# A change to a kernel

A Trainium2 kernel in raw Bass. Each change is traced through the code before it is run; then its result is given, and at the end why.

## The inputs

From the reference program:

~~~python
kernel_name = 'mk_adaln_d2_jaxref_r8_3477c4'
~~~

The reference program's inputs, by name, type and shape:

~~~text
L0_attn_x: float32 [8, 512, 128]
L0_attn_Wq: float32 [128, 128]
L0_attn_bq: float32 [128]
L0_attn_Wk: float32 [128, 128]
L0_attn_bk: float32 [128]
L0_attn_Wv: float32 [128, 128]
L0_attn_bv: float32 [128]
L0_attn_Wo: float32 [128, 128]
L0_attn_bo: float32 [128]
L0_attn_conv_w: float32 [8, 1, 3]
L0_attn_conv_b: float32 [8]
L0_ffn_g1: float32 [128]
L0_ffn_be1: float32 [128]
L0_ffn_mix_w: float32 [128, 128]
L0_ffn_mix_b: float32 [128]
L0_ffn_g2: float32 [128]
L0_ffn_be2: float32 [128]
L0_ffn_router_w: float32 [128, 8]
L0_ffn_w1: float32 [8, 128, 512]
L0_ffn_b1: float32 [8, 512]
L0_ffn_w2: float32 [8, 512, 128]
L0_ffn_b2: float32 [8, 128]
L0_c: float32 [8, 128]
L0_wmod: float32 [128, 768]
L1_attn_in_proj_w: float32 [512, 128]
L1_attn_conv_w: float32 [256, 1, 4]
L1_attn_conv_b: float32 [256]
L1_attn_x_proj_w: float32 [288, 256]
L1_attn_dt_proj_w: float32 [256, 256]
L1_attn_dt_proj_b: float32 [256]
L1_attn_A_log: float32 [256, 16]
L1_attn_D: float32 [256]
L1_attn_out_proj_w: float32 [128, 256]
L1_ffn_router_w: float32 [128, 8]
L1_ffn_router_b: float32 [8]
L1_ffn_w_c_fc: float32 [8, 128, 512]
L1_ffn_b_c_fc: float32 [8, 1, 512]
L1_ffn_w_gate: float32 [8, 128, 512]
L1_ffn_b_gate: float32 [8, 1, 512]
L1_ffn_w_c_proj: float32 [8, 512, 128]
L1_ffn_b_c_proj: float32 [8, 1, 128]
L1_c: float32 [8, 128]
L1_wmod: float32 [128, 768]
~~~

## The kernel

This version passes the check below. Parts that the changes do not touch are left out, as marked.

~~~python
from contextlib import ExitStack
import numpy as np
import concourse.bass as bass
from concourse import mybir
from concourse.alu_op_type import AluOpType as ALU
F32, BF16, F16, I32, U32 = mybir.dt.float32, mybir.dt.bfloat16, mybir.dt.float16, mybir.dt.int32, mybir.dt.uint32
ACT = mybir.ActivationFunctionType
AX = mybir.AxisListType
B, S, D = 8, 512, 128
P = 128
NT = S // P
HEADS, HD = 8, 16
# ... lines 13 to 15 left out
E, F = 8, 512
FC = F // P
DI, NS = 256, 16
DC = DI // P
CAP = int(1.2 * 2 * S // E)
SLOTS = E * CAP
# ... lines 22 to 76 left out
    def up(self, ins):
        ins.then_inc(self.sem, self.unit)
        self.fresh.append(self)
        return ins
    def reached(self, end):
        self.when.append(end + self.lags[len(self.when) % len(self.lags)])
    def at(self, b, i=0):
        assert b * self.per + i >= 0
        return self.sem, (b * self.per + i + 1) * self.unit
# ... lines 86 to 93 left out
    def up(self, ins):
        ins.then_inc(self.sem, 1)
        self.n += 1
        return self.n
# ... lines 98 to 102 left out
def emit(nc, ctx, A, out):
    sb = lambda name, shape, dt=F32: ctx.enter_context(nc.sbuf_tensor(name, shape, dt))
# ... lines 105 to 128 left out
    EARLY = (("Wq", [P, P]), ("Wk", [P, P]), ("Wv", [P, P]), ("WoA", [P, P]), ("WoB", [P, P]), ("Wo", [P, P]),
             ("bq", [P, 1]), ("bk", [P, 1]), ("bv", [P, 1]), ("bo", [P, 1]), ("attn_cb", [P, 1]), ("attn_cw", [P, 3]),
             ("cT", [P, 2, B]), ("A_log", [P, DC, NS]))
    LATER = (("mix_w", [P, P]), ("g1", [P, 1]), ("be1", [P, 1]), ("g2", [P, 1]), ("be2", [P, 1]), ("mix_b", [P, 1]),
             ("router0", [P, E]), ("router1", [P, E]), ("router1_b", [P, E]), ("b1T", [P, E * FC]), ("bfcT", [P, E * FC]),
             ("bgT", [P, E * FC]), ("b2", [E, D]), ("bproj", [E, D]), ("in_projT", [P, 2 * DI]), ("m_cw", [P, DC, 4]),
             ("m_cb", [P, DC]), ("m_D", [P, DC]), ("x_projT", [P, DC, DI + 6 * NS]), ("dt_projT", [P, DC, DI]),
             ("dt_b", [P, DC]), ("out_projT", [P, DC, D]))
    wts = {n: sb("w_" + n, shape) for n, shape in EARLY + LATER}
# ... lines 138 to 140 left out
    modT = [sb(f"modT{l}", [P, B, 6]) for l in range(2)]
    stA = sb("stA", [P, B, 6]); sgn = sb("sgn", [P, B, 6])
    gbo = sb("gbo", [P, B]); bo2 = sb("bo2", [P, 1])
    gbh = sb("gbh", [P, B]); gbb = sb("gbb", [P, B, E])
    wiped, turnedP, gbs = sig("wiped", 5, 16), sig("turnedP", 3), sig("gbs", 4)
    Aneg = sb("Aneg", [P, DC, NS])
    WF = [sb(f"WF_{s}", [P, F]) for s in range(2)]; WG = [sb(f"WG_{s}", [P, F]) for s in range(2)]
    WP = [sb(f"WP_{s}", [P, FC, D]) for s in range(2)]
    W1, W2 = WF, WP
# ... lines 150 to 155 left out
    def sp_up_weights(m):
        layer, e = m // E % 2, m % E
        if m >= 2 * E * B:
            return
        for t, name in (((W1, "w1"),), ((WF, "wfc"), (WG, "wgate")))[layer]:
            upw[e % 2].up(sp.dma_start(t[e % 2][:], A[name][e]))
    def sp_down_weights(m):
        layer, e = m // E % 2, m % E
        if m >= 2 * E * B:
# ... lines 165 to 178 left out
    att, rest = Space("att", 1), Space("rest", 5)
# ... lines 180 to 232 left out
    sil2, gat2, hfc2, hg2 = (sb(n, [P, 2, S]) for n in ("sil", "gat", "hfc", "hg"))
    sil, gat, hfc, hg = ([t[:, u] for u in range(2)] for t in (sil2, gat2, hfc2, hg2))
# ... lines 235 to 237 left out
    CT = rest.c[0][0:E]
    cols = sb("cols", [P, 4, DC, S])
    cpart = sb("cpart", [3 * 32, S], BF16); cmid = sb("cmid", [3 * 32, S], BF16)
    cres = sb("cres", [3 * 32, S])
    oh12 = sb("oh12", [P, PICKS, E], BF16)
    at_f = sb("at_f", [P, PICKS, E]); beyond = sb("beyond", [P, PICKS], I32)
    slot, goes = sb("slot", [P, PICKS], U32), sb("goes", [P, PICKS], U32)
    flat = lambda t: t[:].rearrange("p u t -> p (u t)")
    room = cols[:].rearrange("p n c t -> p (n c t)")
    tokT, resT = room[:, 0:CHUNKS * P], room[:, 2 * CHUNKS * P:3 * CHUNKS * P]
    rowsS = room[:, CHUNKS * P:2 * CHUNKS * P].rearrange("p (c d) -> p c d", d=D)
    back = room[:, 0:PICKS * P].rearrange("p (m d) -> p m d", d=D)
# ... lines 250 to 256 stand in the diff
    rowsBC = rest.hT[0:2 * NS]
    ccs = [sb(f"ccs{i}", [P, S]) for i in range(3)]
    spreadsBC = nc.dram_tensor("spreads", (2 * NS, S), F32, kind="Internal").ap()
    dA, dBx, hc = (rest.bank[0], rest.bank[3], rest.bank[1]), gat + [rest.c[0][:], rest.c[1][:]], hg
    turned_back, added, out1 = sig("turned_back", 4), sig("added", 2), sig("out1", NT)
    mix_ps, mixd, lg_ps, expl, expld = sig("mix_ps"), sig("mixd"), sig("lg_ps", 2), sig("expl", 2), sig("expld", 2)
    chosenT, chosenT_ps, ct_ready, stack_ps, stacks = sig("chosenT"), sig("chosenT_ps"), sig("ct_ready"), sig("stack_ps", 2), sig("stacks")
    spread0, cb0, up0, gated, weighed0, down0 = sig("spread0", E), sig("cb0", E), sig("up0", E * FC), sig("gated", E * FC), sig("weighed0", E * FC), sig("down0", E * FC)
    y0, out0 = sig("y0"), sig("out0", 2)
    proj_in, split_in, conved, xed = sig("proj_in", 4), sig("split_in", 4), sig("conved", 2), sig("xed", 2)
    dt_ps = sig("dt_ps", 2)
    soft, softe, logged, stepped, zeroed = sig("soft"), sig("softe"), sig("logged"), sig("stepped"), sig("zeroed")
# ... lines 269 to 273 left out
    up1, kept1, joined = (sig(n, E * FC) for n in ("up1", "kept1", "joined"))
    tanhs, doubled, down1, resd = (sig(n, E) for n in ("tanhs", "doubled", "down1", "resd"))
    res_ps, res_rows, stored, fetched = sig("res_ps", 3), sig("res_rows", 3), sig("stored", 1, 16, 2.9), sig("fetched", PICKS, 16, 1.6)
    def sp_setup():
        for n, _ in EARLY:
            loaded.up(sp.dma_start(wts[n][:], A[n]))
        loaded.up(sp.dma_start(wmod, A["wmod"].rearrange("l p n -> p l n")))
        xin[0].up(sp.dma_start(xr[0][:], A["x"][0].rearrange("(j p) d -> p j d", p=P)))
        for n, _ in LATER:
            late.up(sp.dma_start(wts[n][:], A[n]))
# ... lines 284 to 292 left out
        built.up(pool.affine_select(out=ident[:], in_=ident[:], compare_op=ALU.not_equal, fill=1.0, base=0,
                                    pattern=[[-1, P]], channel_multiplier=1))
# ... lines 295 to 297 left out
        built.up(pool.affine_select(out=ob, in_=ob, compare_op=ALU.is_ge, fill=0.0, base=0,
                                    pattern=[[-HD, HEADS], [0, HD]], channel_multiplier=1)); pool.wait_ge(*built.at(0, 4))
        built.up(pool.affine_select(out=ob, in_=ob, compare_op=ALU.is_ge, fill=0.0, base=HD - 1,
                                    pattern=[[HD, HEADS], [0, HD]], channel_multiplier=-1))
# ... lines 302 to 304 left out
        built.up(pool.affine_select(out=minus_big[:], in_=minus_big[:], compare_op=ALU.not_equal, fill=-BIG, base=0,
                                    pattern=[[-1, P]], channel_multiplier=1))
# ... lines 307 to 315 left out
        built.up(pool.affine_select(out=upto[:], in_=upto[:], compare_op=ALU.is_ge, fill=0.0, base=0,
                                    pattern=[[1, P]], channel_multiplier=-1))
# ... lines 318 to 326 left out
    def act_setup():
        act.wait_ge(*loaded.all(0))
        siluc.up(act.activation(wts["cT"][:], wts["cT"][:], ACT.Silu))
        siluc.up(act.activation(Aneg[:], wts["A_log"][:], ACT.Exp))
    def pe_setup():
        pe.wait_ge(*loaded.all(0))
        pe.wait_ge(*siluc.at(0, 0))
        for l in range(2):
            for j in range(6):
                mm = pe.matmul(att.bank[l][:, j * B:(j + 1) * B], wmod[:, l, j * P:(j + 1) * P], wts["cT"][:, l, :], start=True, stop=True)
            modp.up(mm)
        bop.up(pe.matmul(att.bank[3][:, 0:1], wts["Wo"][:], wts["bv"][:], start=True, stop=True))
    def dve_setup():
        for n in range(8 * FULL):
            cleared.up(dve.memset(places[:, n:n + 1], float(n + 1)))
        for e in range(E):
            cleared.up(dve.memset(iota_rev[:, :, e:e + 1], float(E - e)))
            cleared.up(dve.memset(base[:, :, e:e + 1], float(CAP * e - 1)))
# ... lines 345 to 348 left out
        ready.up(dve.tensor_scalar(wts["bq"][:], wts["bq"][:], SCALE, None, ALU.mult))
        for l in range(2):
            dve.wait_ge(*modp.at(0, l))
            od.up(dve.tensor_copy(modT[l][:], att.bank[l][:, 0:6 * B].rearrange("p (j b) -> p b j", b=B))); od.settle()
# ... lines 353 to 363 left out
        od.up(dve.tensor_tensor(bo2[:], att.bank[3][:, 0:1], wts["bo"][:], ALU.add)); od.settle()
        ready.up(dve.tensor_scalar(gbo[:], modT[0][:, :, 2], bo2[:], None, ALU.mult))
    def pe_late():
        turnedP.up(pe.transpose(rest.bank[0][:, 0:E], wts["bproj"][:], ident[0:E, 0:E]))
        for k in range(DC):
            for m in range(DC):
                mm = pe.transpose(in_tiles(rest.bank[1])[:, DC * k + m, :], wts["x_projT"][:, k, m * P:(m + 1) * P], ident[:])
# ... lines 371 to 374 left out
        for k in range(DC):
            for m in range(DC):
                mm = pe.matmul(rest.bank[2][:, k * DI:(k + 1) * DI], in_tiles(rest.c[0])[:, DC * k + m, :], wts["dt_projT"][:, m, :],
# ... lines 378 to 380 left out
    def dve_late():
        gbs.up(dve.tensor_scalar(gbh[:], modT[1][:, :, 5], 0.5, None, ALU.mult))
        dve.wait_ge(*turnedP.at(0))
        gbs.up(dve.tensor_tensor(gbb[:], modT[1][:, :, 5:6].broadcast_to([P, B, E]),
                                 rest.bank[0][:, 0:E].rearrange("p (a e) -> p a e", a=1).broadcast_to([P, B, E]), ALU.mult))
# ... lines 386 to 392 left out
        gbs.up(dve.tensor_copy(wts["x_projT"][:, :, 0:DI], rest.bank[2][:].rearrange("p (k m) -> p k m", k=DC)))
# ... lines 394 to 399 left out
    def pe_norm(w, b, k, bank, whole=False):
        for j in range(NT):
            n = k * NT + (NT - 1 if whole else j)
            yield w.normal.at(b, n)
            pe.wait_ge(*w.normal.at(b, n))
            mm = pe.transpose(in_tiles(bank)[:, j, :], w.nrm[:, j, :], ident[:])
        w.turned.up(mm)
        yield 1.32
    def act_norm(w, b, k, bank, scale, shift, dst):
        yield w.turned.at(b, k)
        act.wait_ge(*w.turned.at(b, k))
        w.normed.up(act.activation(dst[:], bank[:], ACT.Identity, bias=shift, scale=scale))
        yield 0.81
# ... lines 413 to 423 stand in the diff
        yield w.rooted.at(b, k)
        dve.wait_ge(*w.rooted.at(b, k))
# ... lines 426 to 432 stand in the diff
        w.rooted.up(pool.tensor_tensor(w.rstd[:], w.vpe[:], halfs[:, 0:NT], ALU.pow))
        yield 1.06
    def dve_split(src, dst, res, last):
        od.up(dve.tensor_copy(dst[:, 0, :], src)); od.settle()
        od.up(dve.tensor_tensor(res, src, dst[:, 0, :], ALU.subtract)); od.settle()
        od.up(dve.tensor_copy(dst[:, 1, :], res)); od.settle()
        last.up(dve.tensor_tensor(dst[:, 2, :], res, dst[:, 1, :], ALU.subtract))
    def sp_bounce(b, n, src, k):
        yield splitted.at(b, k)
        sp.wait_ge(*splitted.at(b, k))
        for a in range(3):
            bounced.up(sp.dma_start(A["bounce"][n, a].rearrange("d (h t) -> h d t", h=HEADS), src[:, a, :]))
# ... lines 445 to 476 left out
    def pe_prepare(b):
        bk = prepare_banks(b)
# ... lines 479 to 484 left out
        k_ps.up(pe.matmul(bk[0][:], wts["Wk"][:], att.hT[:], start=True, stop=True))
# ... lines 486 to 489 left out
        q_ps.up(pe.matmul(bk[1][:], wts["Wq"][:], att.hT[:], start=True, stop=True))
# ... lines 491 to 530 left out
    def pe_values(b):
        bank = prepare_banks(b)[2]
        for j in range(NT):
            mm = pe.matmul(bank[:, j * P:(j + 1) * P], att.hT[:, j * P:(j + 1) * P], wts["Wv"][:], start=True, stop=True)
# ... lines 535 to 537 left out
        bank = prepare_banks(b)[0]
# ... lines 539 to 542 left out
    def act_prepare(b):
        bk, mod = prepare_banks(b), modT[0][:, b]
# ... lines 545 to 550 left out
        kt.up(act.activation(KT[:], bk[0][:], ACT.Identity, bias=wts["bk"][:]))
        yield 0.73
        yield q_ps.at(b)
        act.wait_ge(*q_ps.at(b))
        qt.up(act.activation(QT[:], bk[1][:], ACT.Identity, bias=wts["bq"][:], scale=SCALE))
        yield 0.73
        yield kturned.at(b)
        act.wait_ge(*kturned.at(b))
        krows.up(act.activation(att.nrm[:], in_tiles(bk[0]), ACT.Copy))
        yield 0.63
    def pool_prepare(b):
        yield from pool_norm(att, b, 0)
# ... lines 563 to 569 stand in the diff
        if b:
            yield counted.at(b - 1)
            dve.wait_ge(*counted.at(b - 1))
        yield from dve_norm(att, b, 0, xr[b % 3])
    def dve_values(b):
        bank = prepare_banks(b)[2]
        yield v_ps.at(b)
        dve.wait_ge(*v_ps.at(b))
        for j in range(NT):
            vkept.up(dve.tensor_copy(Vp[:, j, :, 0:HD], bank[:, j * P:(j + 1) * P].rearrange("p (h d) -> p h d", d=HD)))
            yield 0.26
    def dve_prepare(b):
        bk, (c0, c1, c2) = prepare_banks(b), att.c
        yield kt.at(b)
        dve.wait_ge(*kt.at(b))
        od.up(dve.tensor_reduce(km[:], KT[:], AX.X, ALU.add)); od.settle()
        yield 0.72
# ... lines 587 to 593 stand in the diff
            yield bounced.at(b - 1, 8)
            dve.wait_ge(*bounced.at(b - 1, 8))
        dve_split(c1[:], parts, c0[:], splitted)
        yield 2.34
        yield qt.at(b)
        dve.wait_ge(*qt.at(b))
        dve_split(QT[:], parts2, c2[:], splitted)
        yield 2.34
        yield gram_ps.at(b)
        dve.wait_ge(*gram_ps.at(b))
        gramd.up(dve.tensor_tensor(gram[:], bk[3][:, 0:P], ones_block[:], ALU.mult))
        yield 0.33
# ... lines 606 to 654 left out
    def act_refill(b):
# ... lines 656 to 658 left out
            yield mixed.all(b - 1)
            act.wait_ge(*mixed.all(b - 1))
        for i in range(TILES):
            if b and i == CTX:
                yield proj_ps.at(b - 1)
                act.wait_ge(*proj_ps.at(b - 1))
            if b and i == ZT:
                yield outT.at(b - 1)
                act.wait_ge(*outT.at(b - 1))
            if i == TILES - 2:
                yield qcut.all(b)
                act.wait_ge(*qcut.all(b))
# ... lines 671 to 677 stand in the diff
                i = TILES - 1 - n
                if n == 0:
                    yield aim.at(b, k)
                    act.wait_ge(*aim.at(b, k))
                if k == 0:
                    yield zed.at(b, i)
# ... lines 684 to 690 stand in the diff
        over, under = gi["over"][:, 0], gi["under"][:, 0]
        over2, under2 = (gi[n].broadcast_to([P, 2, TILES]) for n in ("over", "under"))
        for k in range(ROUNDS):
            last = k == ROUNDS - 1
            od.settle()
            yield aim.at(b, k)
            dve.wait_ge(*aim.at(b, k))
            for i in range(TILES - SIGNS[k]):
                if k == 0:
                    yield zed.at(b, i)
                    dve.wait_ge(*zed.at(b, i))
                od.up(dve.tensor_scalar(wmask[:, i, :], z_at[i], tc[:, 0, i:i + 1], None, ALU.is_ge, ALU.add,
# ... lines 703 to 706 left out
                yield signed.at(b, sum(SIGNS[:k + 1]) - 1)
                dve.wait_ge(*signed.at(b, sum(SIGNS[:k + 1]) - 1))
                od.up(dve.tensor_scalar(by_act, by_act, -0.5, S / 2.0, ALU.mult, ALU.add))
                yield 0.26
            if k == 0:
                if b:
                    yield attended.at(b - 1)
                    dve.wait_ge(*attended.at(b - 1))
                for n, w in ((0, -FAR), (1, MIDDLE + STEEP * (FAR + GUESS))):
                    od.up(dve.memset(lo_tc[:, n, :], w))
                yield 0.14
            od.settle()
# ... lines 719 to 725 stand in the diff
                yield 0.21
                continue
# ... lines 728 to 734 stand in the diff
                od.up(dve.tensor_tensor(v["tn"], d_tc[:, 0], t, ALU.add)); od.settle()
                yield 0.22
            else:
                od.settle()
                od.up(dve.tensor_tensor(d_tc, lo_tc, hi_tc[:], ALU.subtract)); od.settle()
                yield 0.24
                od.up(dve.reciprocal(v["r"], d_tc[:, 1])); od.settle()
                yield 0.24
                od.up(dve.scalar_tensor_tensor(v["r"], cl, -MIDDLE, v["r"], ALU.add, ALU.mult)); od.settle()
                yield 0.22
                od.up(dve.tensor_tensor(v["r"], v["r"], d_tc[:, 0], ALU.mult)); od.settle()
                yield 0.22
# ... lines 747 to 794 left out
        summed.up(act.activation(gsum[:], sums[:], ACT.Copy))
        yield 0.64
    def dve_rare(ins, n):
        ins.then_inc(s_rare, 1)
        dve.wait_ge(s_rare, n)
        return n + 1
    def dve_ranks(b):
        over = gi["over"][:, 0]
        yield tallied.at(b)
        dve.wait_ge(*tallied.at(b))
        od.up(dve.tensor_copy(flagf[:, 0:TILES], sums[0:1, 0:TILES])); od.settle()
        yield 0.19
# ... lines 807 to 813 stand in the diff
            n = dve_rare(dve.copy_predicated(tc[:, 1], over, hi_tc[:, 1]), n)
            n = dve_rare(dve.tensor_scalar(tc[:, 1], tc[:, 1], 0.0, None, ALU.max), n)
            for i in range(TILES):
                n = dve_rare(dve.tensor_scalar(wmask[:, i, :], z_at[i], tc[:, 0, i:i + 1], None, ALU.is_ge), n)
            dve.sem_clear(s_rare)
        ranked.up(dve.tensor_scalar(g_["rank"][:], tc[:, 1], -1.0, float(TOPK), ALU.mult, ALU.add))
        yield 0.30
    def dve_choice(b):
        yield from dve_ranks(b)
        picked = {}
        for i in range(TILES + 3):
            if 0 <= i - 1 < TILES:
# ... lines 826 to 854 left out
                    dve.sem_clear(s_rare)
            if i > GT and i % GT == 2:
                g = i // GT - 1
                ch = slice(32 * g, 32 * (g + 1))
                yield folded.at(b, g)
                dve.wait_ge(*folded.at(b, g))
                keyed.up(dve.tensor_tensor(att.c[2][ch, :], KT[ch, :], sums[ch, :], ALU.mult))
                yield 0.72
    def pool_choice(b, g):
        lo, hi = g * GT, (g + 1) * GT
        for i in range(lo, hi + 2):
            if lo <= i - 1 < hi:
# ... lines 867 to 878 stand in the diff
        pool_ps.up(pe.matmul(att.bank[0][:], ones_block[:], att.c[0][:], start=True, stop=True))
        yield 1.09
    def act_rescale(b):
        yield pool_ps.at(b)
        act.wait_ge(*pool_ps.at(b))
        padded.up(act.activation(pool_pad[:, 1:S + 1], att.bank[0][:], ACT.Copy))
        yield 0.64
    def dve_rescale(b):
        c0, c1, c2 = att.c
        cw = wts["attn_cw"]
        for g in range(GROUPS):
            yield keyed.at(b, g)
# ... lines 891 to 898 left out
        od.up(dve.tensor_scalar(c0[:], pool_pad[:, 0:S], cw[:, 0:1], wts["attn_cb"][:], ALU.mult, ALU.add)); od.settle()
# ... lines 900 to 949 left out
                    pe.wait_ge(*carried.at(b, n - 1))
                for kc in range(NT):
                    mm = pe.transpose(in_tiles(tbank)[:, kc, :], prob[n % 2][:, kc * P:(kc + 1) * P], ident[:])
                pturned.up(mm)
                yield 0.70
            if i >= 3 and (i - 3) % HEADS == HEADS - 1:
                yield from pe_normalise(b, (i - 3) // HEADS)
    def act_softmax(b):
        for i in range(TILES + 4):
            if 0 <= i - 1 < TILES:
                n = i - 1
                j, h, u = n // HEADS, n % HEADS, n % 2
# ... lines 962 to 973 stand in the diff
                act.wait_ge(*pturned.at(b, n))
                if n >= 2:
# ... lines 976 to 982 stand in the diff
                j, h, u = i // HEADS, i % HEADS, i % 2
                yield scored.at(b, i)
                dve.wait_ge(*scored.at(b, i))
                if i >= 2:
                    yield expd.at(b, i - 2)
# ... lines 988 to 994 stand in the diff
                dve.wait_ge(*expd.at(b, (j + 1) * HEADS - 1))
                if j:
# ... lines 997 to 1009 stand in the diff
                dve.wait_ge(*mixed.at(b, (j + 1) * HEADS - 1))
                divided.up(dve.tensor_tensor(ctx_[:, :, j * P:(j + 1) * P], obank[:, 0:2 * P].rearrange("p (a t) -> p a t", a=2),
                                             och[:], ALU.mult))
                yield 0.46
    def pe_project(b):
        bk = att.bank
        yield divided.all(b)
        pe.wait_ge(*divided.all(b))
        for k, wo in ((0, "WoA"), (1, "WoB")):
            mm = pe.matmul(bk[0][:], wts[wo][:], ctx_[:, k, :], start=k == 0, stop=k == 1)
        proj_ps.up(mm)
# ... lines 1021 to 1027 left out
    def act_project(b):
        yield proj_ps.at(b)
        act.wait_ge(*proj_ps.at(b))
        projected.up(act.activation(gsum[:], att.bank[0][:], ACT.Identity, bias=gbo[:, b:b + 1], scale=modT[0][:, b, 2:3]))
# ... lines 1032 to 1069 left out
    def pe_router(name, bank):
        for j in range(NT):
            mm = pe.matmul(bank[:, j * E:(j + 1) * E], rest.hT[:, j * P:(j + 1) * P], wts[name][:], start=True, stop=True)
# ... lines 1073 to 1076 left out
    def pe_mixture0(b):
# ... lines 1078 to 1089 left out
        mix_ps.up(pe.matmul(side[:], wts["mix_w"][:], c0[:], start=True, stop=True))
# ... lines 1091 to 1110 left out
    def act_mixture0(b):
# ... lines 1112 to 1114 left out
        yield from act_norm(rest, b, 1, side, wts["g1"][:], wts["be1"][:], c0)
        yield from act_norm(rest, b, 2, side, wts["g2"][:], wts["be2"][:], rest.hT)
# ... lines 1117 to 1120 left out
    def dve_mixture0(b):
# ... lines 1122 to 1135 left out
        od.up(dve.scalar_tensor_tensor(c2[:], side[:], wts["mix_b"][:], c0[:], ALU.add, ALU.add)); od.settle()
# ... lines 1137 to 1158 left out
        od.up(dve.tensor_tensor(sm["lg"][:], sm["p"][:], sm["oh1"][:], ALU.subtract)); od.settle()
        yield 0.23
        dve_first_max(sm["lg"], sm["oh2"], sv["v2"], sm["t"])
        yield 1.10
        od.up(dve.tensor_tensor(sm["t"][:], sm["oh1"][:], sm["oh2"][:], ALU.add)); od.settle()
        yield 0.23
        chosenT.up(dve.tensor_tensor(sm["c"][:], sm["t"][:], sm["p"][:], ALU.mult))
        yield 0.23
        yield chosenT_ps.at(b)
        dve.wait_ge(*chosenT_ps.at(b))
        ct_ready.up(dve.tensor_copy(CT, side[0:E]))
        yield 0.72
# ... lines 1171 to 1177 stand in the diff
        pe.wait_ge(*stacks.at(b, 0))
        if b:
            yield res_rows.all(b - 1)
            pe.wait_ge(*res_rows.all(b - 1))
        spread0.up(pe_spread(0, bk[2]))
        yield 0.29
        pe.matmul(bk[3][:], wts["b2"][:], CT, start=True, stop=False)
        yield 1.09
        for n in range(n_all + 3):
            if n >= 3:
                e, c = (n - 3) // FC, (n - 3) % FC
                yield weighed0.at(b, n - 3)
# ... lines 1190 to 1213 left out
    def act_experts0(b):
        bk, n_all = rest.bank, E * FC
        yield spread0.at(b, 0)
        act.wait_ge(*spread0.at(b, 0))
        cb0.up(act.activation(cbs[0][:], bk[2][:], ACT.Copy))
        yield 0.63
        for n in range(n_all + 3):
            if 0 <= n - 1 < n_all:
                m = n - 1
                yield up0.at(b, m)
                act.wait_ge(*up0.at(b, m))
                if m >= 2:
# ... lines 1226 to 1232 stand in the diff
                    act.wait_ge(*spread0.at(b, e))
                    if e >= 2:
# ... lines 1235 to 1241 stand in the diff
        dve.wait_ge(*y0.at(b))
        od.up(dve.tensor_tensor(c0[:], rest.bank[3][:], c2[:], ALU.add)); od.settle()
        yield 0.73
        out0.up(dve.tensor_scalar(c0[:], c0[:], modT[0][:, b, 5:6], None, ALU.mult))
        yield 0.53
        yield from dve_add(b, 0)
    def pool_experts0(b):
        n_all = E * FC
        for n in range(n_all + 3):
            if 0 <= n - 2 < n_all:
                m = n - 2
                e = m // FC
# ... lines 1254 to 1262 left out
    def pe_mamba(b):
        bk = rest.bank
# ... lines 1265 to 1267 left out
        for k in range(2 * DC):
# ... lines 1269 to 1271 left out
            proj_in.up(pe.matmul(bk[k % 3][:], wts["in_projT"][:, k * P:(k + 1) * P], rest.hT[:], start=True, stop=True))
            yield 1.09
        for m in range(DC):
# ... lines 1275 to 1282 left out
            for k in range(DC):
                mm = pe.matmul(bk[m][:], wts["x_projT"][:, k, m * P:(m + 1) * P], xi[:, k, :], start=k == 0, stop=k == DC - 1)
            dt_ps.up(mm)
            yield 2.18
        for k in range(DC):
            mm = pe.matmul(bk[2][0:2 * NS, :], wts["x_projT"][:, k, DI:DI + 2 * NS], xi[:, k, :], start=k == 0, stop=k == DC - 1)
# ... lines 1289 to 1294 left out
    def act_mamba(b):
        bk = rest.bank
# ... lines 1297 to 1310 left out
        for k in range(DC):
# ... lines 1312 to 1316 left out
            xed.up(act.activation(xi[:, k, :], c[k][1][:], ACT.Silu, bias=wts["m_cb"][:, k:k + 1]))
# ... lines 1318 to 1325 left out
        softe.up(act.activation(e, e, ACT.Exp, scale=-1.0))
        yield 1.10
        yield softe.at(b)
        act.wait_ge(*softe.at(b))
        logged.up(act.activation(dl.rearrange("p k t -> p (k t)"), e, ACT.Ln, bias=1.0))
        yield 1.10
    def dve_mamba(b):
        bk, c2 = rest.bank, rest.c[2]
        c = ((rest.c[0], rest.c[1]), (rest.c[2], cbs[0]))
        yield added.at(b, 0)
        dve.wait_ge(*added.at(b, 0))
        yield from dve_norm(rest, b, 3, xr[b % 3])
        for k in range(DC):
            a, z = c[k]
            yield split_in.at(b, k)
# ... lines 1341 to 1349 stand in the diff
            yield 0.79
        for m in range(DC):
            yield dt_ps.at(b, m)
            dve.wait_ge(*dt_ps.at(b, m))
            od.up(dve.tensor_scalar(yz[m], bk[m][:], wts["dt_b"][:, m:m + 1], None, ALU.add))
            yield 0.78
        v, e, q = (t.rearrange("p k t -> p (k t)") for t in (hg2[:], dtx, hfc2[:]))
        od.settle()
        soft.up(dve.scalar_tensor_tensor(e, v, -1.0, v, ALU.mult, ALU.max))
        yield 1.27
        yield softe.at(b)
        dve.wait_ge(*softe.at(b))
# ... lines 1362 to 1399 left out
    def pe_states(b):
        bk = rest.bank
# ... lines 1402 to 1411 left out
        for k in range(DC):
            yield yzd.at(b, k)
            pe.wait_ge(*yzd.at(b, k))
            mm = pe.matmul(bk[0][:], wts["out_projT"][:, k, :], yz[k], start=k == 0, stop=k == DC - 1)
        m_ps.up(mm)
        yield 2.18
        yield from pe_add(b, 1)
    def act_states(b):
        bk = rest.bank
        for n in range(len(turns) + 3):
            if n < len(turns):
                s, k = turns[n]
                if n >= 3:
                    yield seen.at(b, n - 3)
                    act.wait_ge(*seen.at(b, n - 3))
                elif n == 0:
# ... lines 1428 to 1434 stand in the diff
        yield 0.73
    def dve_states(b):
        bk, (c0, c1, c2) = rest.bank, rest.c
        for n in range(len(turns) + 3):
            if 0 <= n - 1 < len(turns):
                m = n - 1
                s, k = turns[m]
                yield decays.at(b, m)
                dve.wait_ge(*decays.at(b, m))
# ... lines 1444 to 1450 stand in the diff
                yield scans.at(b, m)
                dve.wait_ge(*scans.at(b, m))
                yield spreadC[s % 3].at(b, s // 3)
                dve.wait_ge(*spreadC[s % 3].at(b, s // 3))
                if s:
# ... lines 1456 to 1462 stand in the diff
                yield y_done.at(b)
                dve.wait_ge(*y_done.at(b))
            else:
                yield addedY.all(b)
                dve.wait_ge(*addedY.all(b))
            od.up(dve.scalar_tensor_tensor(c[:], xi[:, k, :], wts["m_D"][:, k:k + 1], ysum[:], ALU.mult, ALU.add)); od.settle()
            yield 0.78
            yzd.up(dve.tensor_tensor(yz[k], c[:], sz[:, k, :], ALU.mult))
            yield 0.73
        yield from dve_add(b, 1)
    def pool_states(b):
        for n in range(len(turns) + 3):
            if n < len(turns):
                s, k = turns[n]
                yield spreadB[s % 4].at(b, s // 4)
                pool.wait_ge(*spreadB[s % 4].at(b, s // 4))
                if s == 0:
                    yield stepped.at(b)
                    pool.wait_ge(*stepped.at(b))
                if s >= 2:
# ... lines 1483 to 1489 stand in the diff
                    yield seen.at(b, n - 3)
                    pool.wait_ge(*seen.at(b, n - 3))
                    if s:
                        yield addedY.at(b, s - 1)
                        pool.wait_ge(*addedY.at(b, s - 1))
                    else:
# ... lines 1496 to 1502 stand in the diff
        yield rest.normed.at(b, 4)
        pe.wait_ge(*rest.normed.at(b, 4))
        lg_ps.up(pe_router("router1", bk[2]))
        yield 0.35
        yield picked1.at(b)
        pe.wait_ge(*picked1.at(b))
        pe.matmul(bk[1][:, 0:PICKS * E], upto[:], oh12[:].rearrange("p m e -> p (m e)"), start=True, stop=False)
        yield 0.12
        for m in range(PICKS - 1):
            n = PICKS - 1 - m
            mm = pe.matmul(bk[1][:, (m + 1) * E:PICKS * E], ones_bf[:], oh12[:, m:m + 1, :].broadcast_to([P, n, E]),
                           start=False, stop=m == PICKS - 2)
# ... lines 1515 to 1518 left out
        for n, bank in enumerate(bk[0:3]):
# ... lines 1520 to 1523 left out
    def act_mixture1(b):
        bk = rest.bank
# ... lines 1526 to 1531 left out
        for n, bank in enumerate(bk[0:3]):
# ... lines 1533 to 1535 left out
            tok.up(act.activation(tokT[:, n * S:n * S + w], bank[:, 0:w], ACT.Identity, bias=mod[:, 3:4], scale=mod[:, 4:5]))
            yield 0.71
    def dve_mixture1(b):
        bk = rest.bank
# ... lines 1540 to 1545 left out
        od.up(dve.tensor_tensor(sm["lg"][:], logits, wts["router1_b"][:].rearrange("p (a e) -> p a e", a=1).broadcast_to([P, NT, E]), ALU.add)); od.settle()
# ... lines 1547 to 1559 left out
        at = bk[1][:, 0:PICKS * E].rearrange("p (m e) -> p m e", e=E)
        od.up(dve.scalar_tensor_tensor(at_f[:], at, float(CAP), oh12[:], ALU.is_gt, ALU.mult)); od.settle()
# ... lines 1562 to 1565 left out
        od.up(dve.scalar_tensor_tensor(at_f[:], at, float(CAP), base[:], ALU.min, ALU.add)); od.settle()
# ... lines 1567 to 1588 left out
        yield routed.at(b, 1)
        pool.wait_ge(*routed.at(b, 1))
        if b == 0:
            yield wiped.all(0)
            pool.wait_ge(*wiped.all(0))
        for m in range(PICKS):
            sent_in.up(pool.indirect_dma_start(slots, bass.IndirectOffsetOnAxis(ap=goes[:, m:m + 1], axis=0),
                                               rest.nrm[:, m % NT, :], None))
            yield 1.00
    def sp_mixture1(b):
        yield sent_in.all(b)
        sp.wait_ge(*sent_in.all(b))
        slotted.up(sp.dma_start(rowsS, slots[0:CHUNKS * P].rearrange("(c p) d -> p c d", p=P)))
        yield 0.45
    STEPS1 = E * FC + 9
    def pe_experts1(b):
        bk, n_all = rest.bank, E * FC
        for n in range(STEPS1):
            e, c = n // FC, n % FC
            if n < n_all:
# ... lines 1609 to 1624 stand in the diff
                yield doubled.at(b, e)
                pe.wait_ge(*doubled.at(b, e))
                yield down_at(b, 1, e)
                pe.wait_ge(*down_at(b, 1, e))
                if e:
                    yield resd.at(b, e - 1)
                    pe.wait_ge(*resd.at(b, e - 1))
                for k in range(FC):
                    mm = pe.matmul(bk[2][:, 0:CAP], WP[e % 2][:, k, :], acts[e % 2][:, k * CAP:(k + 1) * CAP],
                                   start=k == 0, stop=k == FC - 1)
                down1.up(mm)
                yield 1.52
        yield resd.all(b)
        pe.wait_ge(*resd.all(b))
        for n in range(3):
            for c in range(4 * n, min(4 * n + 4, CHUNKS)):
                w = min(P, SLOTS - c * P)
                mm = pe.transpose(in_tiles(bk[n])[0:w, c % 4, :], resT[:, c * P:c * P + w], ident[:])
            res_ps.up(mm)
            yield 0.70
    def act_experts1(b):
        bk, n_all = rest.bank, E * FC
        yield gbs.at(0, 1)
        act.wait_ge(*gbs.at(0, 1))
        for n in range(STEPS1):
# ... lines 1650 to 1659 stand in the diff
                yield joined.at(b, FC * e + FC - 1)
                act.wait_ge(*joined.at(b, FC * e + FC - 1))
                if e >= 2:
                    yield down1.at(b, e - 2)
                    act.wait_ge(*down1.at(b, e - 2))
                tanhs.up(act.activation(acts[e % 2], prods[e % 2], ACT.Tanh, scale=0.5))
                yield 0.62
            if n >= 8 and (n - 8) % FC == 0 and (n - 8) // FC < E:
                e = (n - 8) // FC
                yield down1.at(b, e)
                act.wait_ge(*down1.at(b, e))
                resd.up(act.activation(resT[:, e * CAP:(e + 1) * CAP], bk[2][:, 0:CAP], ACT.Identity,
                                       bias=gbb[:, b, e:e + 1], scale=gbh[:, b:b + 1]))
                yield 0.38
        for n in range(3):
            w = min(4, CHUNKS - 4 * n)
            yield res_ps.at(b, n)
            act.wait_ge(*res_ps.at(b, n))
            if n < 2:
                res_rows.up(act.activation(rowsS[:, 4 * n:4 * n + 4, :], in_tiles(bk[n]), ACT.Copy))
                yield 0.62
            else:
                oa.up(act.activation(rowsS[:, 8, :], bk[n][:, 0:P], ACT.Copy))
                yield 0.32
                res_rows.up(act.activation(rowsS[0:SLOTS - 9 * P, 9, :], bk[n][0:SLOTS - 9 * P, P:2 * P], ACT.Copy))
                yield 0.32
    def dve_experts1(b):
        bk, n_all = rest.bank, E * FC
        for n in range(STEPS1):
            if n < n_all:
                e, c = n // FC, n % FC
                yield kept1.at(b, n)
                dve.wait_ge(*kept1.at(b, n))
# ... lines 1693 to 1701 stand in the diff
                dve.wait_ge(*tanhs.at(b, e))
                doubled.up(dve.scalar_tensor_tensor(acts[e % 2], acts[e % 2], 1.0, prods[e % 2], ALU.add, ALU.mult))
                yield 0.73
    def dve_finish(b):
        yield fetched.all(b)
        dve.wait_ge(*fetched.all(b))
        x = xr[b % 3]
        for i, p in enumerate(("p1", "p2")):
# ... lines 1710 to 1716 stand in the diff
        yield stored.at(b)
# ... lines 1718 to 1724 stand in the diff
        stored.up(sp.dma_start(results.rearrange("(c p) d -> p c d", p=P), rowsS))
        yield 0.45
        yield out1.all(b)
        sp.wait_ge(*out1.all(b))
        sent.up(sp.dma_start(out[b].rearrange("(j p) d -> p j d", p=P), xr[b % 3][:]))
        yield 0.45
    def sp_rows():
        for b in range(1, B):
            if b >= 3:
                yield sent.at(b - 3)
                sp.wait_ge(*sent.at(b - 3))
            xin[b % 3].up(sp.dma_start(xr[b % 3][:], A["x"][b].rearrange("(j p) d -> p j d", p=P)))
            yield 0.45
    def sp_ups():
        for m in range(2 * E * B - 2):
            b, layer, e = m // (2 * E), m // E % 2, m % E
            used = (up0, up1)[layer].at(b, FC * e + FC - 1)
# ... lines 1742 to 1745 left out
    def sp_downs():
        for m in range(2 * E * B - 2):
# ... lines 1748 to 1753 left out
    every = range(B)
# ... lines 1755 to 1882 left out
    def weave(threads):
# ... lines 1884 to 1890 left out
        def due(t):
            work, marks = TIMETABLE[threads[t][1]]
            b = min(int(done[t] / work), B - 1)
# ... lines 1894 to 1937 left out
    sp.wait_ge(*sent.at(B - 1))
def kernel(**inputs):
# ... lines 1940 to 1948 left out
    data = {
# ... lines 1950 to 1959 left out
        "bfcT": a["L1_ffn_b_c_fc"].reshape(E * FC, P).T, "bgT": a["L1_ffn_b_gate"].reshape(E * FC, P).T,
# ... lines 1961 to 1975 left out
    out = nc.dram_tensor("out", (B, S, D), F32, kind="ExternalOutput").ap()
# ... lines 1977 to 1979 left out
~~~

## The check

Each version is built for the chip and then run in the instruction-level simulator with its race detector on. The run must end, and the outputs must be finite and agree with the reference within bounds. A version can fail by a data race, a semaphore race, a deadlock, NaN or inf, wrong values, a read of memory that it has not written, or a refusal by the build. The simulator fills memory that was never written with NaN and refuses most reads of bytes that still belong to an earlier tile. The race detector takes semaphore waits and drains, with what follows from them, as order. Queue order serves between TensorE's matmuls and transposes, except in the row-tile case below; on another engine it does not order a compute instruction's write after an earlier compute instruction's read, whatever the distance. It also counts as data races, when nothing orders them, two engines on one PSUM bank and 32-partition quadrant, reads included; two matmuls from different row tiles of one tiling mode into one bank and quadrant; and two Pool instructions in which different Q7 cores both read or both write the same 16 partitions, the cores being counted from each operand's start partition. A wait on an engine's compute instruction covers its earlier compute instructions. Most reads of SBUF or PSUM bytes last written under another tensor's name are refused, padding included.

## Change 1, to the kernel above

~~~diff
--- before.py
+++ after.py
@@ -250,7 +250,9 @@
     wide = FC * CAP
     prods = [flat(hg2)[:, 0:wide], flat(gat2)[:, 0:wide]]
     acts = [flat(sil2)[:, 0:wide], flat(hfc2)[:, 0:wide]]
-    hid = [flat(hfc2)[:, wide + u * CAP:wide + (u + 1) * CAP] for u in range(2)]
+    hid = [flat(hfc2)[:, wide + u * CAP:wide + (u + 1) * CAP] for u in range(2)] + [flat(sil2)[:, wide:wide + CAP]]
+    ups_fc = [rest.bank[0][:, 0:CAP], rest.bank[1][:, 0:CAP], rest.bank[0][:, 2 * CAP:3 * CAP]]
+    ups_g = [rest.bank[0][:, CAP:2 * CAP], rest.bank[1][:, CAP:2 * CAP], rest.bank[1][:, 2 * CAP:3 * CAP]]
     xpad = [sb(f"xpad{k}", [P, 3 + S]) for k in range(DC)]
     xi, sz, dl, dtx = (cols[:, n] for n in range(4))
     yz = hg
@@ -413,11 +415,11 @@
     def dve_norm(w, b, k, src):
         for j in range(NT):
             od.up(dve.bn_stats(w.stats[:, j, :], src[:, j, :]))
-            yield 0.26
+            yield 0.22
         od.settle()
         for j in range(NT):
             od.up(dve.bn_aggr(w.mv[:, j, :], w.stats[:, j, :]))
-            yield 0.13
+            yield 0.1
         od.settle()
         w.var.up(dve.tensor_scalar(w.vpe[:], w.mv[:, :, 1], LN_EPS, None, ALU.add))
         yield 0.21
@@ -426,7 +428,7 @@
         for j in range(NT):
             w.normal.up(dve.tensor_scalar(w.nrm[:, j, :], src[:, j, :], w.mv[:, j, 0:1], w.rstd[:, j:j + 1],
                                           ALU.subtract, ALU.mult))
-            yield 0.36
+            yield 0.3
     def pool_norm(w, b, k):
         yield w.var.at(b, k)
         pool.wait_ge(*w.var.at(b, k))
@@ -563,7 +565,7 @@
         yield lens.at(b)
         pool.wait_ge(*lens.at(b))
         roots.up(pool.tensor_tensor(row_scale[:], row_ms[:], halfs[:], ALU.pow))
-        yield 1.20
+        yield 5.4
     def dve_rows(b):
         yield xin[b % 3].at(b // 3)
         dve.wait_ge(*xin[b % 3].at(b // 3))
@@ -587,7 +589,7 @@
         od.up(dve.tensor_scalar(km[:], km[:], -1.0 / S, None, ALU.mult)); od.settle()
         yield 0.19
         centred.up(dve.tensor_scalar(c1[:], KT[:], km[:], None, ALU.add))
-        yield 0.84
+        yield 0.53
         yield centred.at(b)
         dve.wait_ge(*centred.at(b))
         if b:
@@ -671,7 +673,7 @@
             yield raw.at(b, i)
             act.wait_ge(*raw.at(b, i))
             zed.up(act.activation(z_at[i], att.bank[i % 3][:], ACT.Copy, scale=row_scale[:, i:i + 1]))
-            yield 0.63
+            yield 0.6
     def act_search(b):
         for k in range(ROUNDS):
             for n in range(SIGNS[k]):
@@ -684,7 +686,7 @@
                     act.wait_ge(*zed.at(b, i))
                 signed.up(act.activation(wmask[:, i, :], z_at[i], ACT.Sign, scale=-1.0, bias=tc[:, 0, i:i + 1],
                                          accum_out=tc[:, 1, i:i + 1]))
-                yield 0.73
+                yield 0.68
     def dve_search(b):
         v = {n: w[:] for n, w in g_.items()}
         t, c, tl, cl = tc[:, 0], tc[:, 1], lo_tc[:, 0], lo_tc[:, 1]
@@ -719,7 +721,7 @@
             od.up(dve.tensor_scalar(over, c, WIN_HI + 0.5, None, ALU.is_gt))
             yield 0.26
             od.up(dve.tensor_scalar(under, c, WIN_LO - 0.5, None, ALU.is_lt))
-            yield 0.22
+            yield 0.1
             od.settle()
             if last:
                 counted.up(dve.scalar_tensor_tensor(v["bad"], c, WIN_HI + 0.5, under, ALU.is_gt, ALU.max))
@@ -728,7 +730,7 @@
             od.up(dve.copy_predicated(lo_tc, over2, tc[:]))
             yield 0.25
             od.up(dve.copy_predicated(hi_tc[:], under2, tc[:]))
-            yield 0.25
+            yield 0.14
             if k < 1:
                 od.up(dve.tensor_scalar(d_tc[:, 0], c, -MIDDLE, SLOPE, ALU.add, ALU.mult)); od.settle()
                 yield 0.22
@@ -807,7 +809,7 @@
         od.up(dve.tensor_reduce(flagf[:, TILES:TILES + 1], flagf[:, 0:TILES], AX.X, ALU.add)); od.settle()
         yield 0.19
         od.up(dve.tensor_copy(flag[:], flagf[:])); od.settle()
-        yield 0.70
+        yield 0.21
         rare = dve.value_load(flag[0:1, TILES:TILES + 1], min_val=0, max_val=P * TILES)
         with dve.If(rare > 0):
             n = dve_rare(dve.copy_predicated(tc[:, 0], over, hi_tc[:, 0]), 1)
@@ -867,12 +869,12 @@
                 yield masked.at(b, i - 1)
                 pool.wait_ge(*masked.at(b, i - 1))
                 weighed.up(pool.tensor_scalar(wmask[:, i - 1, :], wmask[:, i - 1, :], W_HI - W_LO, W_LO, ALU.mult, ALU.add))
-                yield 0.67
+                yield 0.64
     def dve_guess(b):
         for n, v in ((0, FAR), (1, MIDDLE - STEEP * (FAR - GUESS))):
             od.up(dve.memset(hi_tc[:, n, :], v))
         aim.up(dve.memset(tc[:, 0, :], GUESS))
-        yield 0.3
+        yield 0.13
     def pe_rescale(b):
         yield pooled.at(b)
         pe.wait_ge(*pooled.at(b))
@@ -962,12 +964,12 @@
                 yield emph.at(b, n)
                 act.wait_ge(*emph.at(b, n))
                 oa.up(act.activation(nmx[:, j, h:h + 1], mx[:, j, h:h + 1], ACT.Copy, scale=-1.0)); oa.settle()
-                yield 0.18
+                yield 0.26
                 if n >= 2:
                     yield pturned.at(b, n - 2)
                     act.wait_ge(*pturned.at(b, n - 2))
                 expd.up(act.activation(prob[u], tsc[u], ACT.Exp, bias=nmx[:, j, h:h + 1], accum_out=rsum[:, j, h:h + 1]))
-                yield 0.88
+                yield 0.77
             if 0 <= i - 2 < TILES:
                 n = i - 2
                 yield pturned.at(b, n)
@@ -976,7 +978,7 @@
                     yield mixed.at(b, n - 2)
                     act.wait_ge(*mixed.at(b, n - 2))
                 carried.up(act.activation(pT[n % 2], in_tiles(tbank), ACT.Copy))
-                yield 0.53
+                yield 0.56
     def dve_softmax(b):
         for i in range(TILES + 4):
             if i < TILES:
@@ -988,7 +990,7 @@
                     dve.wait_ge(*expd.at(b, i - 2))
                 emph.up(dve.tensor_tensor_reduce(tsc[u], lbank[:], wmask[:, h * NT + j, :], 1.0 / W_LO, -BIG, ALU.mult,
                                                  ALU.max, mx[:, j, h:h + 1]))
-                yield 0.74
+                yield 0.63
             if i >= 3 and (i - 3) % HEADS == HEADS - 1:
                 j = (i - 3) // HEADS
                 yield expd.at(b, (j + 1) * HEADS - 1)
@@ -997,13 +999,13 @@
                     yield shareT.at(b, j - 1)
                     dve.wait_ge(*shareT.at(b, j - 1))
                 od.up(dve.reciprocal(rrec[:, j], rsum[:, j])); od.settle()
-                yield 0.23
+                yield 0.15
                 shared.up(dve.tensor_copy(rexp[:, :, 0:HD], rrec[:, j].rearrange("p (h a) -> p h a", a=1).broadcast_to([P, HEADS, HD])))
-                yield 0.68
+                yield 0.26
                 yield shareT.at(b, j)
                 dve.wait_ge(*shareT.at(b, j))
                 chosen.up(dve.tensor_copy(och[:], obank[:, 2 * P:4 * P].rearrange("p (a t) -> p a t", a=2)))
-                yield 0.46
+                yield 0.36
                 yield chosen.at(b, j)
                 dve.wait_ge(*chosen.at(b, j))
                 yield mixed.at(b, (j + 1) * HEADS - 1)
@@ -1171,7 +1173,7 @@
         yield stack_ps.at(b, 0)
         dve.wait_ge(*stack_ps.at(b, 0))
         dve_split_stacked(side[0:96, :], stacks)
-        yield 2.20
+        yield 2.87
     def pe_experts0(b):
         bk, n_all = rest.bank, E * FC
         yield stacks.at(b, 0)
@@ -1226,7 +1228,7 @@
                     yield weighed0.at(b, m - 2)
                     act.wait_ge(*weighed0.at(b, m - 2))
                 gated.up(act.activation(sil[m % 2], bk[m % 2][:], ACT.Silu, bias=wts["b1T"][:, m:m + 1]))
-                yield 0.71
+                yield 0.69
                 if n % FC == 2 and n // FC + 1 < E:
                     e = n // FC + 1
                     yield spread0.at(b, e)
@@ -1235,7 +1237,7 @@
                         yield weighed0.at(b, FC * (e - 1) - 1)
                         act.wait_ge(*weighed0.at(b, FC * (e - 1) - 1))
                     cb0.up(act.activation(cbs[e % 2][:], bk[2][:], ACT.Copy))
-                    yield 0.63
+                    yield 0.5
     def dve_experts0(b):
         c0, c1, c2 = rest.c
         yield y0.at(b)
@@ -1341,9 +1343,9 @@
             dve.wait_ge(*split_in.at(b, k))
             cw = wts["m_cw"][:, k, :]
             od.up(dve.tensor_scalar(a[:], xpad[k][:, 0:S], cw[:, 0:1], None, ALU.mult)); od.settle()
-            yield 0.52
+            yield 0.41
             od.up(dve.scalar_tensor_tensor(z[:], xpad[k][:, 1:1 + S], cw[:, 1:2], a[:], ALU.mult, ALU.add)); od.settle()
-            yield 0.99
+            yield 0.79
             od.up(dve.scalar_tensor_tensor(a[:], xpad[k][:, 2:2 + S], cw[:, 2:3], z[:], ALU.mult, ALU.add)); od.settle()
             yield 0.79
             conved.up(dve.scalar_tensor_tensor(z[:], xpad[k][:, 3:3 + S], cw[:, 3:4], a[:], ALU.mult, ALU.add))
@@ -1428,7 +1430,7 @@
                     yield stepped.at(b)
                     act.wait_ge(*stepped.at(b))
                 decays.up(act.activation(dA[n % 3][:], dl[:, k, :], ACT.Exp, scale=Aneg[:, k, s:s + 1]))
-                yield 0.76
+                yield 0.7
         yield m_ps.at(b)
         act.wait_ge(*m_ps.at(b))
         out0.up(act.activation(rest.c[0][:], bk[0][:], ACT.Copy, scale=modT[1][:, b, 2:3]))
@@ -1444,7 +1446,7 @@
                 yield inputs.at(b, m)
                 dve.wait_ge(*inputs.at(b, m))
                 scans.up(dve.tensor_tensor_scan(dA[m % 3][:], dA[m % 3][:], dBx[2 * k + s % 2], 0.0, ALU.mult, ALU.add))
-                yield 1.22
+                yield 1.15
             if 0 <= n - 2 < len(turns):
                 m = n - 2
                 s, k = turns[m]
@@ -1456,7 +1458,7 @@
                     yield (summedY, addedY)[k].at(b, s - 1)
                     dve.wait_ge(*(summedY, addedY)[k].at(b, s - 1))
                 seen.up(dve.tensor_tensor(hc[k], dA[m % 3][:], ccs[s % 3][:], ALU.mult))
-                yield 0.72
+                yield 0.61
         for k in range(DC):
             c, ysum = (c0, c1)[k], (bk[2], c2)[k]
             if k == 0:
@@ -1483,7 +1485,7 @@
                     yield scans.at(b, n - 2 * DC)
                     pool.wait_ge(*scans.at(b, n - 2 * DC))
                 inputs.up(pool.tensor_tensor(dBx[2 * k + s % 2], dtx[:, k, :], cbs[s % 4][:], ALU.mult))
-                yield 1.32
+                yield 1.25
             if n >= 3:
                 s, k = turns[n - 3]
                 if k == 1:
@@ -1496,7 +1498,7 @@
                         yield zeroed.at(b)
                         pool.wait_ge(*zeroed.at(b))
                     addedY.up(pool.tensor_tensor(rest.c[2][:], rest.c[2][:], hc[1], ALU.add))
-                    yield 1.32
+                    yield 1.27
     def pe_mixture1(b):
         bk = rest.bank
         yield from pe_norm(rest, b, 4, rest.bank[0])
@@ -1609,16 +1611,16 @@
                 if n == 0:
                     yield tok.at(b, 2)
                     pe.wait_ge(*tok.at(b, 2))
-                if n >= 2:
-                    yield joined.at(b, n - 2)
-                    pe.wait_ge(*joined.at(b, n - 2))
+                if n >= 3:
+                    yield joined.at(b, n - 3)
+                    pe.wait_ge(*joined.at(b, n - 3))
                 if c == 0:
                     yield up_at(b, 1, e)
                     pe.wait_ge(*up_at(b, 1, e))
                 x = tokT[:, e * CAP:(e + 1) * CAP]
-                pe.matmul(bk[n % 2][:, 0:CAP], WF[e % 2][:, c * P:(c + 1) * P], x, start=True, stop=True)
+                pe.matmul(ups_fc[n % 3], WF[e % 2][:, c * P:(c + 1) * P], x, start=True, stop=True)
                 yield 0.38
-                up1.up(pe.matmul(bk[n % 2][:, CAP:2 * CAP], WG[e % 2][:, c * P:(c + 1) * P], x, start=True, stop=True))
+                up1.up(pe.matmul(ups_g[n % 3], WG[e % 2][:, c * P:(c + 1) * P], x, start=True, stop=True))
                 yield 0.38
             if n >= 7 and (n - 7) % FC == 0 and (n - 7) // FC < E:
                 e = (n - 7) // FC
@@ -1650,10 +1652,10 @@
             if n < n_all:
                 yield up1.at(b, n)
                 act.wait_ge(*up1.at(b, n))
-                if n >= 2:
-                    yield joined.at(b, n - 2)
-                    act.wait_ge(*joined.at(b, n - 2))
-                kept1.up(act.activation(hid[n % 2], bk[n % 2][:, 0:CAP], ACT.Identity, bias=wts["bfcT"][:, n:n + 1]))
+                if n >= 3:
+                    yield joined.at(b, n - 3)
+                    act.wait_ge(*joined.at(b, n - 3))
+                kept1.up(act.activation(hid[n % 3], ups_fc[n % 3], ACT.Identity, bias=wts["bfcT"][:, n:n + 1]))
                 yield 0.36
             if n >= 4 and (n - 4) % FC == 0 and (n - 4) // FC < E:
                 e = (n - 4) // FC
@@ -1693,9 +1695,9 @@
                 if c == 0 and e >= 2:
                     yield doubled.at(b, e - 2)
                     dve.wait_ge(*doubled.at(b, e - 2))
-                joined.up(dve.scalar_tensor_tensor(prods[e % 2][:, c * CAP:(c + 1) * CAP], bk[n % 2][:, CAP:2 * CAP],
-                                                   wts["bgT"][:, n:n + 1], hid[n % 2], ALU.add, ALU.mult))
-                yield 0.32
+                joined.up(dve.scalar_tensor_tensor(prods[e % 2][:, c * CAP:(c + 1) * CAP], ups_g[n % 3],
+                                                   wts["bgT"][:, n:n + 1], hid[n % 3], ALU.add, ALU.mult))
+                yield 0.36
             if n >= 5 and (n - 5) % FC == 0 and (n - 5) // FC < E:
                 e = (n - 5) // FC
                 yield tanhs.at(b, e)
@@ -1710,7 +1712,7 @@
             for j in range(NT):
                 done = (od if i == 0 else out1).up(dve.scalar_tensor_tensor(x[:, j, :], back[:, i * NT + j, :], sv[p][:, j:j + 1], x[:, j, :],
                                                                              ALU.mult, ALU.add))
-                yield 0.32
+                yield 0.62
             if i == 0:
                 od.settle()
     def pool_finish(b):
@@ -1718,7 +1720,7 @@
         pool.wait_ge(*stored.at(b))
         for m in range(PICKS):
             fetched.up(pool.indirect_dma_start(back[:, m, :], None, results, bass.IndirectOffsetOnAxis(ap=slot[:, m:m + 1], axis=0)))
-            yield 1.00
+            yield 1.13
     def sp_finish(b):
         yield res_rows.all(b)
         sp.wait_ge(*res_rows.all(b))
~~~

### Trace

1. The hunks in order.
- Hunk 250: `hid` gains `flat(sil2)[:, wide:wide + CAP]`. New lists `ups_fc` and `ups_g` are views of `rest.bank[0]` and `rest.bank[1]`.
- Hunks 413, 426, 563, 587, 671, 684, 719, 728, 807, 867, 962, 976, 988, 997, 1171, 1226, 1235, 1341, 1428, 1444, 1456, 1483, 1496, 1710, 1718: only numbers after `yield` change. These are the weaver's time estimates; operands, waits and increments stay.
- Hunk 867 also changes only the yields after `weighed` and after the `aim` memset.
- Hunk 1609 (`pe_experts1`): the wait on `joined` goes from n - 2 to n - 3, and the outputs become `ups_fc[n % 3]` and `ups_g[n % 3]`.
- Hunk 1650 (`act_experts1`): the wait on `joined` goes from n - 2 to n - 3. It reads `ups_fc[n % 3]` and writes `hid[n % 3]`.
- Hunk 1693 (`dve_experts1`): reads `ups_g[n % 3]` and `hid[n % 3]`; the yield becomes 0.36.

2. Sizes. CAP = int(1.2 * 2 * 512 / 8) = int(153.6) = 153, FC = 4, wide = 612. `flat(sil2)` has 2 * 512 = 1024 columns. `hid[0]` is hfc 612..765, `hid[1]` is hfc 765..918, `hid[2]` is sil 612..765. `acts[0]` is sil 0..612 and `acts[1]` is hfc 0..612. All lie inside and none overlap. The views exist under names already allocated, so no space is added.

3. PSUM views. `rest.bank[0]` takes 512-column fp32 matmuls whole, as in `proj_in.up(pe.matmul(bk[k % 3][:], ...))`, so one view is one 2 KiB bank. The layout is then:
- n % 3 = 0: fc in bank 0 columns 0..153, g in bank 0 columns 153..306.
- n % 3 = 1: fc in bank 1 columns 0..153, g in bank 1 columns 153..306.
- n % 3 = 2: fc in bank 0 columns 306..459, g in bank 1 columns 306..459.
The largest end is 459, below 512. Each matmul stays in one bank, with the full K = 128 and M = 128, so there are no row tiles.

4. Does `start=True` of one group destroy another? The PSUM page of the Trainium skill says `first_mm` clears bits, not data, over the bank and quadrants. Each group here is a single matmul with `start=True, stop=True`, and nothing accumulates later onto columns 0..306 while columns 306..459 are written. The values survive.

5. Are the bytes reused safely? At n = 3 PE writes bank 0 columns 0..306 after `pe.wait_ge(*joined.at(b, 0))`. joined(0) is the DVE instruction that reads `ups_g[0]`, and it follows `kept1.at(b, 0)`, which read `ups_fc[0]`. By address, the ring of three is closed. For `hid`, ACT at n = 3 writes `hid[0]` after joined(0), the only reader of it. At n = 31, slot 1 was last used at n = 28, and joined(28) is waited for. Addresses hold.

6. By bank it is a different question, because the check counts two engines on one bank and quadrant, reads included. Can PE at n = 2 write bank 0 while ACT or DVE reads it for n = 0? First trips:
- n = 0: PE waits for tok and up_at, writes bank 0 twice and raises up1(0). ACT waits for up1(0) and reads bank 0 columns 0..153. DVE waits for kept1(0) and reads bank 0 columns 153..306.
- n = 1: PE has no `joined` wait (`if n >= 3`) and c = 1, so no up_at wait. It writes bank 1.
- n = 2: still no `joined` wait, c = 2. `pe.matmul(ups_fc[2], ...)` writes bank 0 columns 306..459.
Nothing in PE's waits at n = 1 or n = 2 refers to kept1(0) or joined(0). The preceding waits of PE in this thread (tok, up_at) are earlier than up1(0) and cannot cover them. So the n = 2 write is unordered with ACT's kept1(0) read and DVE's joined(0) read, all on bank 0, all 128 partitions.

7. Could the branch for `n >= 7` supply an order? It starts at n = 7 and waits for doubled(e), not at n = 2. Interleaved attention instructions on PE could wait for later ACT or DVE increments by accident. The weaver's lines are left out, but such a wait would have to fall at this spot in every trip of 32 and for 8 batches.

8. The two readers. ACT at n = 2 reads `ups_fc[2]` in bank 0 after up1(2), with no joined wait since n < 3. DVE's joined(0) reads bank 0. Is there an order from joined(0) to kept1(2)? ACT waits only on up1(2), and PE's n = 2 waited on nothing of DVE. None appears, so this is a read against a read in one bank.

9. Middle trip, n = 15 (15 % 3 = 0). PE waits for joined(12) and, as c = 3, nothing more. It writes bank 0 columns 0..306. ACT's kept1(14) reads `ups_fc[2]`, bank 0 columns 306..459, after up1(14). PE's wait on joined(12) says nothing about kept1(14). That is a write against a read in one bank. At n = 16 PE writes bank 1, while DVE's joined(14) reads `ups_g[2]` in bank 1; PE waits only for joined(13). Same kind of pair.
Last trip, n = 31 (31 % 3 = 1): PE writes bank 1 after joined(28), while joined(29) reads bank 1 at 306..459. Unordered again.

10. Contrast with the version before. PE at n waited for joined(n - 2), the last reader in bank n % 2, so the other bank was the only one being read. ACT at n and DVE at n - 1 were likewise in different banks. The third slot, split over both banks, removes this separation. The PSUM page of the Trainium skill states that guarding goes by bank and quadrant, not by address, and that disjoint columns still collide.

11. Remaining places. `hid[2]` in sil2: ACT writes it first at n = 2. Its earlier use is as `sil[1]` in layer 0's experts, and tok and the mixture lie between. DVE reads it after kept1(2), so it is written first. DVE takes one PSUM tensor, `ups_g`, and one SBUF tensor, `hid`, which is legal. For deadlock, the waits were only loosened. Altered yields change the interleaving but no wait, and the left-out weaver cannot be judged further.

12. Weighing. Values, sizes and address reuse hold. The bank pairs of steps 6, 8 and 9 recur through every batch with no wait between them. The forecast is a data race report on PSUM banks 0 and 1 of `rest`, first met around n = 2 of the first `experts1`: PE's `ups_fc[2]` write against the reads of n = 0.

Verdict before the run: it fails with a data race (chance of passing: 4 in 100).

### Result

The version failed with a data race.

~~~text
PsumBankConflict: PSUM bank conflict (core 0): Activation READ(ps_rest1) and the earlier PE WRITE(ps_rest1) both use PSUM bank 5, partitions 0-31, and nothing orders them: the earlier instruction is PE instruction #1107 and engine Activation is only synchronized with PE instructions through #1105.
Prior Instruction I-10189 :  PE Matmult out=[dt.float32@ps_rest1_set+306:[[512, 128], [1, 153]]] in=[dt.float32@cols_set:[[4096, 128], [1, 153]], dt.float32@WG_0_set+256:[[512, 128], [1, 128]]] start_tensor_calc=True stop_tensor_calc=True tile_size=(128, 128) tile_position=(0, 0)  update:S[s_up1]++1
Current Instruction I-10188 : ACT Activation wait:S[s_up1]>=2 out=[dt.float32@hfc_set+765:[[1024, 128], [1, 153]]] in=[dt.float32@ps_rest1_set:[[512, 128], [1, 153]], dt.float32@w_bfcT_set+1:[[32, 128], [1, 1]], 1, 0] func=ActivationFunctionType.Identity  update:S[s_kept1]++1
~~~

## Why change 1 failed

Another version passed the same check. Against the failing version:

~~~diff
--- before.py
+++ after.py
@@ -251,8 +251,6 @@
     prods = [flat(hg2)[:, 0:wide], flat(gat2)[:, 0:wide]]
     acts = [flat(sil2)[:, 0:wide], flat(hfc2)[:, 0:wide]]
     hid = [flat(hfc2)[:, wide + u * CAP:wide + (u + 1) * CAP] for u in range(2)] + [flat(sil2)[:, wide:wide + CAP]]
-    ups_fc = [rest.bank[0][:, 0:CAP], rest.bank[1][:, 0:CAP], rest.bank[0][:, 2 * CAP:3 * CAP]]
-    ups_g = [rest.bank[0][:, CAP:2 * CAP], rest.bank[1][:, CAP:2 * CAP], rest.bank[1][:, 2 * CAP:3 * CAP]]
     xpad = [sb(f"xpad{k}", [P, 3 + S]) for k in range(DC)]
     xi, sz, dl, dtx = (cols[:, n] for n in range(4))
     yz = hg
@@ -1603,24 +1601,27 @@
         slotted.up(sp.dma_start(rowsS, slots[0:CHUNKS * P].rearrange("(c p) d -> p c d", p=P)))
         yield 0.45
     STEPS1 = E * FC + 9
+    def ups_of(b):
+        return rest.bank[0:2] + ([rest.bank[3]] if b == B - 1 else [])
     def pe_experts1(b):
         bk, n_all = rest.bank, E * FC
+        ups = ups_of(b)
         for n in range(STEPS1):
             e, c = n // FC, n % FC
             if n < n_all:
                 if n == 0:
                     yield tok.at(b, 2)
                     pe.wait_ge(*tok.at(b, 2))
-                if n >= 3:
-                    yield joined.at(b, n - 3)
-                    pe.wait_ge(*joined.at(b, n - 3))
+                if n >= len(ups):
+                    yield joined.at(b, n - len(ups))
+                    pe.wait_ge(*joined.at(b, n - len(ups)))
                 if c == 0:
                     yield up_at(b, 1, e)
                     pe.wait_ge(*up_at(b, 1, e))
                 x = tokT[:, e * CAP:(e + 1) * CAP]
-                pe.matmul(ups_fc[n % 3], WF[e % 2][:, c * P:(c + 1) * P], x, start=True, stop=True)
+                pe.matmul(ups[n % len(ups)][:, 0:CAP], WF[e % 2][:, c * P:(c + 1) * P], x, start=True, stop=True)
                 yield 0.38
-                up1.up(pe.matmul(ups_g[n % 3], WG[e % 2][:, c * P:(c + 1) * P], x, start=True, stop=True))
+                up1.up(pe.matmul(ups[n % len(ups)][:, CAP:2 * CAP], WG[e % 2][:, c * P:(c + 1) * P], x, start=True, stop=True))
                 yield 0.38
             if n >= 7 and (n - 7) % FC == 0 and (n - 7) // FC < E:
                 e = (n - 7) // FC
@@ -1646,16 +1647,17 @@
             yield 0.70
     def act_experts1(b):
         bk, n_all = rest.bank, E * FC
+        ups = ups_of(b)
         yield gbs.at(0, 1)
         act.wait_ge(*gbs.at(0, 1))
         for n in range(STEPS1):
             if n < n_all:
                 yield up1.at(b, n)
                 act.wait_ge(*up1.at(b, n))
-                if n >= 3:
-                    yield joined.at(b, n - 3)
-                    act.wait_ge(*joined.at(b, n - 3))
-                kept1.up(act.activation(hid[n % 3], ups_fc[n % 3], ACT.Identity, bias=wts["bfcT"][:, n:n + 1]))
+                if n >= len(ups):
+                    yield joined.at(b, n - len(ups))
+                    act.wait_ge(*joined.at(b, n - len(ups)))
+                kept1.up(act.activation(hid[n % len(ups)], ups[n % len(ups)][:, 0:CAP], ACT.Identity, bias=wts["bfcT"][:, n:n + 1]))
                 yield 0.36
             if n >= 4 and (n - 4) % FC == 0 and (n - 4) // FC < E:
                 e = (n - 4) // FC
@@ -1687,6 +1689,7 @@
                 yield 0.32
     def dve_experts1(b):
         bk, n_all = rest.bank, E * FC
+        ups = ups_of(b)
         for n in range(STEPS1):
             if n < n_all:
                 e, c = n // FC, n % FC
@@ -1695,8 +1698,8 @@
                 if c == 0 and e >= 2:
                     yield doubled.at(b, e - 2)
                     dve.wait_ge(*doubled.at(b, e - 2))
-                joined.up(dve.scalar_tensor_tensor(prods[e % 2][:, c * CAP:(c + 1) * CAP], ups_g[n % 3],
-                                                   wts["bgT"][:, n:n + 1], hid[n % 3], ALU.add, ALU.mult))
+                joined.up(dve.scalar_tensor_tensor(prods[e % 2][:, c * CAP:(c + 1) * CAP], ups[n % len(ups)][:, CAP:2 * CAP],
+                                                   wts["bgT"][:, n:n + 1], hid[n % len(ups)], ALU.add, ALU.mult))
                 yield 0.36
             if n >= 5 and (n - 5) % FC == 0 and (n - 5) // FC < E:
                 e = (n - 5) // FC
~~~

Slot 2 is split over banks that slots 0 and 1 use: `ups_g` ends in `rest.bank[1][:, 2 * CAP:3 * CAP]`. The message names PE's gate matmul of n = 2 (output `ps_rest1_set+306`, weights `WG_0_set+256`, so c = 2) and ACT's `kept1` of n = 1 (reads `ps_rest1_set`, bias `w_bfcT_set+1`, output column 765 = 612 + 153). ACT waits for `s_up1` >= 2, which reaches PE #1105; the two matmuls of n = 2 follow, and the gate one is #1107. At n = 2, `if n >= 3` gives PE no `joined` wait. The columns are disjoint (0..153 and 306..459), but the check's rule goes by bank and quadrant.

In the passing kernel both products of n were in `bk[n % 2]`, and PE waited for `joined` of n - 2, which follows `kept1` of n - 2, so both readers of that bank had finished.

The repair cures it: `ups_of` gives whole banks, two in most batches and `rest.bank[3]` as a third at b = B - 1. PE waits for `joined.at(b, n - len(ups))`, the last reader of that same bank.

A chip would be harmed where the two overlap: the PSUM page measured a TensorE write against a ScalarE read at disjoint columns as `PSUM_COLLISION`, mostly with wrong data read. This version was not run on a chip.

The trace in hindsight. The forecast was right. Steps 6, 9 and 10 decide it: one slot spread over both banks, guarded only by address. Step 12 is off on the pair: "PE's `ups_fc[2]` write against the reads of n = 0" is bank 0, while the message reports the `ups_g[2]` write in `rest.bank[1]` against `kept1` of n = 1. Step 6 walked n = 2 without that write. Its bank 0 pair has no ordering wait in the printed lines, but the weave is left out and no run shows it; the same holds for steps 8 and 9. Step 9 is also wrong that at n = 16 "PE waits only for joined(13)": n = 16 has c = 0, so PE waits for `up_at(b, 1, 4)` too, and the `n >= 7` branch of n = 15 has just waited for `doubled.at(b, 2)`, which DVE issues after `joined` of 13 and before `joined` of 14. No printed wait among these covers `joined` of 14. Step 7's doubt about an accidental order is settled for the reported pair. The sums 153, 612, 765 and 459 recount correctly.

To carry over. When a PSUM ring gains a slot made of spare columns in banks already in the ring, check for every write that the readers of all slots sharing that bank are waited for, not just those of the same columns.
